# A change to a kernel

A Trainium2 kernel in raw Bass. Each change is traced through the code before it is run; then its result is given, and at the end why.

## The inputs

From the reference program:

~~~python
kernel_name = 'mk_flamingo_gated_d1_seqx_r4_4faa87'
~~~

The reference program's inputs, by name, type and shape:

~~~text
x: float32 [8, 512, 256]
ctx_1024: float32 [8, 512, 256]
g_xattn: float32 [1]
g_ffn: float32 [1]
L0_xattn_wq: float32 [256, 256]
L0_xattn_bq: float32 [256]
L0_xattn_wk: float32 [256, 256]
L0_xattn_bk: float32 [256]
L0_xattn_wv: float32 [256, 256]
L0_xattn_bv: float32 [256]
L0_xattn_wo: float32 [256, 256]
L0_xattn_bo: float32 [256]
L0_xattn_pos_bias: float32 [512, 512]
L0_xattn_gamma: float32 [256]
L0_xattn_beta: float32 [256]
L0_xattn_w1: float32 [256, 1024]
L0_xattn_b1: float32 [1024]
L0_xattn_w2: float32 [1024, 256]
L0_xattn_b2: float32 [256]
L0_ffn_W_r: float32 [256, 256]
L0_ffn_W_k: float32 [256, 256]
L0_ffn_W_v: float32 [256, 256]
L0_ffn_mu_r: float32 [256]
L0_ffn_mu_k: float32 [256]
~~~

## The kernel

This version passes the check below. Parts that the changes do not touch are left out, as marked.

~~~python
from contextlib import ExitStack
import concourse.bass as bass
from concourse import mybir
F32 = mybir.dt.float32
F32R = mybir.dt.float32r
ALU = mybir.AluOpType
ACT = mybir.ActivationFunctionType
AX_X = mybir.AxisListType.X
P = 128
BATCH = 8
T = 512
D = 256
H = 1024
BAND = 64
EPS = 1e-5
TT = T // P
DC = D // P
HC = H // P
NQ = HC // 2
PAIR = 1024
HD = 6
NU = 8
C_BQ, C_BK, C_BV, C_GAMMA, C_BETA, C_MUR, C_MUK, C_B2, C_B1 = range(0, 9 * DC, DC)
C_GX = C_B1 + HC
C_GF = C_GX + 1
NVEC = C_GF + 1
def flamingo_gated_block(nc, A_x, A_ctx, A_vec, A_rows, A_pos, A_wk, A_wq, A_wv, A_wo,
                         A_w1, A_w2, A_fk, A_fr, A_fv, out):
    ctx = ExitStack()
    with ctx:
        def sb(name, cols, dt=F32):
            return ctx.enter_context(nc.sbuf_tensor(name, [P, cols], dt))[:, :]
        def sem(name):
            return ctx.enter_context(nc.semaphore(name))
        ident = sb("ident", P)
        vec = sb("vec", NVEC)
# ... lines 37 to 39 left out
        beta_t = sb("beta_t", D)
        bo_rows = sb("bo_rows", D)
        minus_half, minus_one, eps_col = sb("minus_half", TT), sb("minus_one", TT), sb("eps_col", TT)
        unit_cols = [PAIR] * (NU - 1) + [DC * D]
        w_hi = [sb(f"w_hi{u}", unit_cols[u], F32R) for u in range(NU)]
        w_lo = [sb(f"w_lo{u}", unit_cols[u], F32R) for u in range(NU)]
        ew_hi = sb("ew_hi", TT * T, F32R)
        ew_lo = sb("ew_lo", TT * T, F32R)
        pos_nmax = sb("pos_nmax", TT)
        emb = [sb(f"emb{p}", TT * D) for p in range(2)]
        norm = sb("norm", TT * D)
        emb_hi, emb_lo = sb("emb_hi", DC * T, F32R), sb("emb_lo", DC * T, F32R)
        y = sb("y", DC * T)
        ek_t = y
        gate_q = sb("gate_q", DC * T)
        ek_hi, ek_lo = sb("ek_hi", TT * D, F32R), sb("ek_lo", TT * D, F32R)
        y_hi, y_lo = ek_hi, ek_lo
        ev_hi, ev_lo = sb("ev_hi", TT * D, F32R), sb("ev_lo", TT * D, F32R)
# ... lines 58 to 76 left out
        UNIT_STAGE = [0, 1, 0, 1, 2, 3, 2, 3]
        KINDS = ("head", "mid", "ff", "fin")
# ... lines 79 to 86 left out
        ps = ctx.enter_context(nc.psum_tensor("ps", [P, 4 * PAIR], F32))
        def bank(pair, b=0, n=512):
            o = pair * PAIR + 512 * b
            return ps[:, o:o + n]
        def pair(k):
            return ps[:, k * PAIR:(k + 1) * PAIR]
        x_landed, ctx_landed, again_landed, out_stored = sem("x_landed"), sem("ctx_landed"), sem("again_landed"), sem("out_stored")
        vec_landed, rows_landed = sem("vec_landed"), sem("rows_landed")
        unit_landed = [sem(f"unit_landed{u}") for u in range(NU)]
        pos_landed = [sem(f"pos_landed{u}") for u in range(2)]
        ident_set, const_set, dve_const, act_const = sem("ident_set"), sem("const_set"), sem("dve_const"), sem("act_const")
        w_hi_done, w_lo_done = sem("w_hi_done"), sem("w_lo_done")
        pos_masked, pos_max_done, pos_exp_done = sem("pos_masked"), sem("pos_max_done"), sem("pos_exp_done")
        pos_turned, ew_hi_done, ew_lo_done = sem("pos_turned"), sem("ew_hi_done"), sem("ew_lo_done")
# ... lines 101 to 111 left out
        ek_turned, ek_hi_done, ek_lo_done = sem("ek_turned"), sem("ek_hi_done"), sem("ek_lo_done")
        ev_done, ev_hi_done, ev_lo_done = sem("ev_done"), sem("ev_hi_done"), sem("ev_lo_done")
        den_done, num_done, recip_done, ratio_done = sem("den_done"), sem("num_done"), sem("recip_done"), sem("ratio_done")
# ... lines 115 to 117 left out
        w1_done, relu_dve_done, relu_act_done = sem("w1_done"), sem("relu_dve_done"), sem("relu_act_done")
        hid_hi_done, hid_lo_done, w2_done = sem("hid_hi_done"), sem("hid_lo_done"), sem("w2_done")
        x_beta_done, scaled_done, x1_done = sem("x_beta_done"), sem("scaled_done"), sem("x1_done")
        fin_turned, xn_t_done, delta_done = sem("fin_turned"), sem("xn_t_done"), sem("delta_done")
# ... lines 122 to 127 left out
        def after(eng, s, count):
            if not isinstance(count, int) or count > 0:
                eng.wait_ge(s, count)
        def most(count, top):
            return min(count, top) if isinstance(count, int) else count
        def has(n):
            return not isinstance(n, int) or 0 <= n < BATCH
        def f32(ap):
            return ap.bitcast(F32)
        def tile(ap, a, n=D):
            return ap[:, a * n:(a + 1) * n]
        def low(eng, dst, src, hi, ready, count, done):
            eng.wait_ge(ready, count)
            eng.tensor_tensor(dst, src, f32(hi), ALU.subtract).then_inc(done, 1)
        def hidden_low(eng, n, q):
            low(eng, hid_lo[q % 2], hid[q % 2], hid_hi[q % 2], hid_hi_done, NQ * n + q + 1, hid_lo_done)
        def xk_low(eng, n):
            low(eng, xk_lo, xk, xk_hi, xk_hi_done, n + 1, xk_lo_done)
        def xr_low(eng, n):
            low(eng, xr_lo, xr, xr_hi, xr_hi_done, n + 1, xr_lo_done)
        def sq_low(eng, n):
            low(eng, sq_lo, xk, sq_hi, sq_hi_done, n + 1, sq_lo_done)
        def make_emb(eng, n, p):
            eng.wait_ge(ctx_landed, 16 * (n + 1))
            eng.wait_ge(norm_done["head"], TT * (n + 1))
            eng.tensor_tensor(emb[p], norm, emb[p], ALU.add).then_inc(emb_done, 1)
        def delta_of(eng, n):
            eng.wait_ge(xn_t_done, n + 1)
            after(eng, out_stored, 16 * n)
            xv = xn_t.rearrange("p (c t) -> p c t", c=DC)
            eng.tensor_tensor(delta.rearrange("p (c t) -> p c t", c=DC), xv[:, :, 1:T + 1], xv[:, :, 0:T],
                              ALU.subtract).then_inc(delta_done, 1)
        def x1_of(n):
            return emb[BATCH % 2] if isinstance(n, int) and n == BATCH - 1 else x1
        def run_steps(eng, step):
            step(0, 0)
            step(1, 1)
            with eng.Fori(1, 3) as i:
                step(2 * i, 0)
                step(2 * i + 1, 1)
            for n in range(BATCH - 2, BATCH):
                step(n, n % 2)
        HP = [0, 2, 0, 1]
        block = ctx.enter_context(nc.Block())
        def rows_of(a, n):
            return a.rearrange("b (a p) d -> p b a d", p=P)[:, bass.ds(n, 1)]
        UNITS = [((A_wk, 0), (A_wq, 0)), ((A_wv, 0), (A_wo, 0)), None, None, None, None,
                 ((A_fk, 0), (A_fr, 0)), ((A_fv, 0),)]
        def load_unit(eng, u):
            dst = stage[UNIT_STAGE[u]]
            if UNITS[u] is not None:
                for k, (a, _) in enumerate(UNITS[u]):
                    eng.dma_start(dst[:, 512 * k:512 * (k + 1)].rearrange("p (c n) -> p c n", c=DC),
                                  a.rearrange("(c p) n -> p c n", p=P)).then_inc(unit_landed[u], 16)
            elif u < 4:
                eng.dma_start(dst, A_w1[(u - 2) * P:(u - 1) * P, :]).then_inc(unit_landed[u], 16)
            else:
                eng.dma_start(dst.rearrange("p (c n) -> p c n", c=4),
                              A_w2.rearrange("(c p) n -> p c n", p=P)[:, 4 * (u - 4):4 * (u - 3)]
                              ).then_inc(unit_landed[u], 16)
        def unit_count(u):
            return 16 * (len(UNITS[u]) if UNITS[u] is not None else 1)
        @block.sync
        def _(sp):
            def batch_dma(sb_tile, dram, n):
                return sb_tile.rearrange("p (b a d) -> p b a d", b=1, a=TT), rows_of(dram, n)
            def load_x(n):
                if has(n - 4) and not (isinstance(n, int) and n < 4):
                    sp.wait_ge(sq_lo_done, n - 3)
                after(sp, norm_done["head"], TT * n)
                sp.dma_start(*batch_dma(x_in, A_x, n)).then_inc(x_landed, 16)
            def load_ctx(n, p):
                after(sp, res_done, n - 1)
                after(sp, emb_done, n)
                sp.dma_start(*batch_dma(emb[p], A_ctx, n)).then_inc(ctx_landed, 16)
            def load_again(n):
                after(sp, x1_done, TT * n)
                sp.dma_start(*batch_dma(x_beta, A_x, n)).then_inc(again_landed, 16)
            def store(n):
                sp.wait_ge(out_done, n + 1)
                sp.dma_start(rows_of(out, n), out_sb.rearrange("p (b a d) -> p b a d", b=1, a=TT)).then_inc(out_stored, 16)
            load_x(0)
            sp.dma_start(vec, A_vec).then_inc(vec_landed, 16)
            load_ctx(0, 0)
            load_unit(sp, 0)
            load_x(1)
            load_ctx(1, 1)
            for u in (2, 3):
                sp.wait_ge(w_lo_done, u - 1)
                load_unit(sp, u)
            sp.wait_ge(pos_turned, 2)
            load_unit(sp, 4)
            load_unit(sp, 5)
            for u in (6, 7):
                sp.wait_ge(w_lo_done, u - 1)
                load_unit(sp, u)
            def step(i, p):
                if has(i - 1):
                    load_again(i - 1)
                if has(i + 2):
                    load_x(i + 2)
                    load_ctx(i + 2, p)
                if has(i - 2):
                    store(i - 2)
# ... lines 232 to 234 left out
            store(BATCH - 1)
            sp.wait_ge(out_stored, 16 * BATCH)
        @block.gpsimd
        def _(pool):
# ... lines 239 to 252 left out
            def add_row(ap, row, done):
                v = ap.rearrange("p (a d) -> p a d", a=TT)
                r = row.rearrange("p (o d) -> p o d", o=1).to_broadcast([P, TT, D])
                pool.tensor_tensor(v, v, r, ALU.add).then_inc(done, 1)
            def emb_plus_bo(n, p):
                pool.wait_ge(emb_turned, n + 1)
                pool.wait_ge(rows_landed, 48)
                add_row(emb[p], bo_rows, emb_bo_done)
            def x_plus_beta(n):
                pool.wait_ge(dve_const, 2)
                pool.wait_ge(again_landed, 16 * (n + 1))
                add_row(x_beta, beta_t, x_beta_done)
            def ev_low(n):
                low(pool, ev_lo, val, ev_hi, ev_hi_done, n + 1, ev_lo_done)
# ... lines 267 to 286 left out
            def step(i, p):
                a, b, d, e = i - 2, i - 1, i + 1, i + 2
                if has(a):
                    delta_of(pool, a)
                ev_low(i)
                if has(b):
                    hidden_low(pool, b, 1)
                if has(a):
                    xk_low(pool, a)
                    xr_low(pool, a)
                if has(d):
                    emb_plus_bo(d, 1 - p)
                low(pool, y_lo, y, y_hi, y_hi_done, i + 1, y_lo_done)
                if has(a):
                    sq_low(pool, a)
                if has(b):
                    hidden_low(pool, b, 2)
                stats("mid", i)
                if has(b):
                    x_plus_beta(b)
                    hidden_low(pool, b, 3)
                if has(e):
                    stats("head", e)
                if has(b):
                    stats("ff", b)
                if has(e):
                    make_emb(pool, e, p)
                hidden_low(pool, i, 0)
                if has(b):
                    stats("fin", b)
# ... lines 317 to 326 left out
        def _(dve):
# ... lines 328 to 338 left out
            def head_stats(n):
                dve.wait_ge(x_landed, 16 * (n + 1))
                row_stats("head", n, x_in)
            def emb_low(n):
                dve.wait_ge(emb_hi_done, n + 1)
                dve.tensor_tensor(emb_lo, pair(0), f32(emb_hi), ALU.subtract).then_inc(emb_lo_done, 1)
            def key_max(n):
                dve.wait_ge(k_done, n + 1)
                after(dve, kshift_done, n)
                dve.tensor_reduce(kmax, pair(1).rearrange("p (c t) -> p c t", c=DC), AX_X, ALU.max).then_inc(kmax_done, 1)
                dve.wait_ge(kmax_done, n + 1)
                after(dve, kbias_done, n)
                dve.tensor_tensor(kshift, kmax, vec[:, C_BK:C_BK + DC], ALU.add).then_inc(kshift_done, 1)
                dve.wait_ge(kshift_done, n + 1)
                after(dve, ek_done, DC * n)
                dve.tensor_tensor(kbias, vec[:, C_BK:C_BK + DC], kshift, ALU.subtract).then_inc(kbias_done, 1)
            def key_parts(n):
                dve.wait_ge(ek_hi_done, n + 1)
                dve.tensor_tensor(ek_lo, pair(0), f32(ek_hi), ALU.subtract).then_inc(ek_lo_done, 1)
                dve.wait_ge(val_done, n + 1)
                dve.tensor_tensor(val, pair(0), val, ALU.mult).then_inc(ev_done, 1)
            def unit_low(u):
                dve.wait_ge(w_hi_done, u + 1)
                n = unit_cols[u]
                dve.tensor_tensor(w_lo[u][:, :n], stage[UNIT_STAGE[u]][:, :n], f32(w_hi[u])[:, :n],
                                  ALU.subtract).then_inc(w_lo_done, 1)
            def recip(n, c):
                dve.wait_ge(den_done, DC * n + c + 1)
                if c == 0:
                    dve.wait_ge(ek_turned, n + 1)
                dve.reciprocal(tile(y, c, T), bank(1, c)).then_inc(recip_done, 1)
            def make_y(n):
                for c in range(DC):
                    dve.wait_ge(num_done, DC * n + c + 1)
                    dve.wait_ge(recip_done, DC * n + c + 1)
                    dve.tensor_tensor(tile(y, c, T), bank(2, c), tile(y, c, T), ALU.mult).then_inc(ratio_done, 1)
                dve.wait_ge(gate_q_done, n + 1)
                for c in range(DC):
                    dve.wait_ge(ratio_done, DC * n + c + 1)
                    dve.scalar_tensor_tensor(out=tile(y, c, T), in0=tile(y, c, T), scalar=vec[:, C_BV + c:C_BV + c + 1],
                                             in1=tile(gate_q, c, T), op0=ALU.add, op1=ALU.mult).then_inc(y_done, 1)
            def scale_ff(n):
                dve.wait_ge(rs_done["ff"], n + 1)
# ... lines 382 to 385 left out
                for a in range(TT):
                    dve.scalar_tensor_tensor(out=tile(x1_of(n), a), in0=tile(pair(3), a), scalar=mv["ff"][:, 2 * a:2 * a + 1],
                                             in1=gamma_t, op0=ALU.subtract, op1=ALU.mult).then_inc(scaled_done, 1)
            def finish_x1(n):
                dve.wait_ge(x_beta_done, n + 1)
                for a in range(TT):
                    dve.wait_ge(scaled_done, TT * n + a + 1)
                    dve.scalar_tensor_tensor(out=tile(x1_of(n), a), in0=tile(x1_of(n), a), scalar=rs["ff"][:, a:a + 1],
                                             in1=tile(x_beta, a), op0=ALU.mult, op1=ALU.add).then_inc(x1_done, 1)
            def ff_sum(n):
                dve.wait_ge(w2_done, NQ * (n + 1))
                after(dve, norm_done["mid"], most(TT * (n + 2), TT * BATCH))
                for c in range(DC):
                    dve.scalar_tensor_tensor(out=tile(res, c, T), in0=bank(3, c), scalar=vec[:, C_B2 + c:C_B2 + c + 1],
                                             in1=tile(a_t, c, T), op0=ALU.add, op1=ALU.add).then_inc(ff_sum_done, 1)
            def ff_stats(n):
                dve.wait_ge(ff_turned, n + 1)
                row_stats("ff", n, pair(3))
            def fin_stats(n):
                dve.wait_ge(x1_done, TT * (n + 1))
                row_stats("fin", n, x1_of(n))
            def mixed(n, dst, mu, done):
                dve.wait_ge(delta_done, n + 1)
                for c in range(DC):
                    dve.scalar_tensor_tensor(out=tile(dst, c, T), in0=tile(delta, c, T), scalar=vec[:, mu + c:mu + c + 1],
                                             in1=xn_t[:, c * (T + 1):c * (T + 1) + T], op0=ALU.mult, op1=ALU.add
                                             ).then_inc(done, 1)
            def mix_k(n):
                dve.wait_ge(norm_done["head"], most(TT * (n + 4), TT * BATCH))
                mixed(n, xk, C_MUK, xk_done)
            def mix_r(n):
                mixed(n, xr, C_MUR, xr_done)
            def square(n):
                dve.wait_ge(relu_k_done, n + 1)
                dve.tensor_tensor(xk, xk, pair(0), ALU.mult).then_inc(sq_done, 1)
# ... lines 421 to 428 left out
            def attention_sum(n, p):
                dve.wait_ge(wo_done, n + 1)
                dve.wait_ge(emb_bo_done, n + 1)
                after(dve, ff_turned, n - 1)
                dve.wait_ge(ev_lo_done, n + 1)
                dve.tensor_tensor(res, pair(2), emb[p], ALU.add).then_inc(res_done, 1)
                dve.wait_ge(res_done, n + 1)
                row_stats("mid", n, res)
            def make_a(n):
                dve.wait_ge(mid_turned, n + 1)
                after(dve, ff_sum_done, DC * n)
                for c in range(DC):
                    dve.tensor_scalar(tile(a_t, c, T), bank(2, c), vec[:, C_GAMMA + c:C_GAMMA + c + 1],
                                      vec[:, C_BETA + c:C_BETA + c + 1], ALU.mult, ALU.add).then_inc(a_done, 1)
            def a_low(n):
                dve.wait_ge(a_hi_done, DC * (n + 1))
                dve.tensor_tensor(a_lo, a_t, f32(a_hi), ALU.subtract).then_inc(a_lo_done, 1)
            def relu_half(n, q):
                j = NQ * n + q
                dve.wait_ge(w1_done, j + 1)
                after(dve, hid_lo_done, j - 1)
                dve.tensor_scalar(hid[q % 2][:, 0:512], bank(HP[q], 0), vec[:, C_B1 + 2 * q:C_B1 + 2 * q + 1], 0.0,
                                  ALU.add, ALU.max).then_inc(relu_dve_done, 1)
            dve.memset(xn_t[:, 0:1], 0.0).then_inc(const_set, 1)
            dve.memset(xn_t[:, T + 1:T + 2], 0.0).then_inc(const_set, 1)
# ... lines 454 to 458 left out
            for u in range(2):
                dve.wait_ge(pos_masked, 2 * u + 2)
                dve.tensor_reduce(pos_nmax[:, 2 * u:2 * u + 2], stage[2 + u].rearrange("p (a j) -> p a j", a=2), AX_X,
                                  ALU.max, negate=True).then_inc(pos_max_done, 1)
                if u == 0:
                    key_max(0)
            head_stats(1)
            for u in range(2):
                dve.wait_ge(ew_hi_done, u + 1)
                dve.tensor_tensor(tile(ew_lo, u, PAIR), pair(2 + u), f32(tile(ew_hi, u, PAIR)), ALU.subtract).then_inc(ew_lo_done, 1)
            key_parts(0)
            dve.wait_ge(act_const, 3)
            dve.wait_ge(rows_landed, 48)
            dve.tensor_scalar(gamma_t, gamma_t, gates[:, 0:1], None, ALU.mult).then_inc(dve_const, 1)
            dve.tensor_scalar(beta_t, beta_t, gates[:, 0:1], None, ALU.mult).then_inc(dve_const, 1)
            dve.tensor_scalar(gates[:, 1:2], gates[:, 2:3], 0.5, None, ALU.mult).then_inc(dve_const, 1)
            dve.wait_ge(dve_const, 3)
            unit_low(2)
            unit_low(3)
            def step(i, p):
                a, b, d, e = i - 2, i - 1, i + 1, i + 2
                first = isinstance(i, int) and i == 0
                recip(i, 0)
                if first:
                    unit_low(4)
                if has(a):
                    mix_k(a)
                if has(d):
                    emb_low(d)
                recip(i, 1)
                if has(a):
                    mix_r(a)
                make_y(i)
                if has(a):
                    square(a)
                if has(d):
                    key_max(d)
                if first:
                    unit_low(5)
                if has(b):
                    relu_half(b, 2)
                attention_sum(i, p)
                if first:
                    unit_low(6)
                    unit_low(7)
                if has(b):
                    relu_half(b, 3)
                if has(a):
                    finish(a)
                if has(e):
                    head_stats(e)
                if has(b):
                    ff_sum(b)
                make_a(i)
                if has(b):
                    ff_stats(b)
                a_low(i)
                if has(b):
                    scale_ff(b)
                relu_half(i, 0)
                if has(b):
                    finish_x1(b)
                    fin_stats(b)
                relu_half(i, 1)
                if has(d):
                    key_parts(d)
# ... lines 525 to 550 left out
        def _(act):
            def normalise(kind, n, src):
                if kind == "head":
                    after(act, mid_turned, n - 1)
                    after(act, emb_done, n)
                elif kind == "mid":
                    after(act, fin_turned, n - 1)
                    after(act, emb_done, most(n + 2, BATCH))
                else:
                    act.wait_ge(mid_turned, most(n + 2, BATCH))
                    act.wait_ge(emb_done, most(n + 4, BATCH))
                act.wait_ge(nmr_done[kind], n + 1)
                for a in range(TT):
                    act.activation(tile(norm, a), tile(src, a), ACT.Identity, bias=nmr[kind][:, a:a + 1],
                                   scale=rs[kind][:, a:a + 1]).then_inc(norm_done[kind], 1)
            def unit_high(u):
                act.wait_ge(unit_landed[u], unit_count(u))
                n = unit_cols[u]
                act.activation(w_hi[u][:, :n], stage[UNIT_STAGE[u]][:, :n], ACT.Copy).then_inc(w_hi_done, 1)
            def emb_high(n):
                act.wait_ge(emb_turned, n + 1)
                act.activation(emb_hi, pair(0), ACT.Copy).then_inc(emb_hi_done, 1)
            def exp_keys(n):
                act.wait_ge(kbias_done, n + 1)
                after(act, y_lo_done, n)
                for c in range(DC):
                    act.activation(tile(ek_t, c, T), bank(1, c), ACT.Exp, bias=kbias[:, c:c + 1]).then_inc(ek_done, 1)
            def keep_values(n, src=1):
                act.wait_ge(v_done, n + 1)
                after(act, ff_turned, n - 1)
                after(act, norm_done["mid"], TT * n)
                act.activation(val, pair(src), ACT.Copy).then_inc(val_done, 1)
            def tanh_q(n, src=1):
                act.wait_ge(q_done, n + 1)
                after(act, y_done, DC * n)
                for c in range(DC):
                    act.activation(tile(gate_q, c, T), bank(src, c), ACT.Tanh, bias=half_bq[:, c:c + 1], scale=0.5
                                   ).then_inc(tanh_q_done, 1)
            def sigmoid_q(n):
                act.wait_ge(tanh_q_done, DC * (n + 1))
                act.activation(gate_q, gate_q, ACT.Copy, bias=0.5, scale=0.5).then_inc(gate_q_done, 1)
            def ek_high(n):
                act.wait_ge(ek_turned, n + 1)
                after(act, wo_done, n)
                act.activation(ek_hi, pair(0), ACT.Copy).then_inc(ek_hi_done, 1)
            def ev_high(n):
                act.wait_ge(ev_done, n + 1)
                after(act, fv_done, n - 2)
                act.activation(ev_hi, val, ACT.Copy).then_inc(ev_hi_done, 1)
            def turned_copy(n):
                act.wait_ge(fin_turned, n + 1)
                after(act, xr_done, DC * n)
                act.activation(xn_t.rearrange("p (c t) -> p c t", c=DC)[:, :, 1:T + 1],
                               pair(2).rearrange("p (c t) -> p c t", c=DC), ACT.Copy).then_inc(xn_t_done, 1)
            def mixed_high(n):
                act.wait_ge(xk_done, DC * (n + 1))
                act.activation(xk_hi, xk, ACT.Copy).then_inc(xk_hi_done, 1)
            def mixed_r_high(n):
                act.wait_ge(xr_done, DC * (n + 1))
                act.activation(xr_hi, xr, ACT.Copy).then_inc(xr_hi_done, 1)
            def relu_k(n):
                act.wait_ge(fk_done, n + 1)
                act.wait_ge(xk_lo_done, n + 1)
                act.activation(xk, pair(0), ACT.Relu).then_inc(relu_k_done, 1)
            def tanh_r(n):
                act.wait_ge(fr_done, n + 1)
                act.activation(xr, pair(2), ACT.Tanh, scale=0.5).then_inc(tanh_r_done, 1)
            def square_high(n):
                act.wait_ge(sq_done, n + 1)
                act.wait_ge(num_done, most(DC * (n + 3), DC * BATCH))
                act.activation(sq_hi, xk, ACT.Copy).then_inc(sq_hi_done, 1)
            def y_high(n):
                act.wait_ge(y_done, DC * (n + 1))
                act.activation(y_hi, y, ACT.Copy).then_inc(y_hi_done, 1)
            def a_high(n):
                after(act, w1_done, NQ * n)
                for c in range(DC):
                    act.wait_ge(a_done, DC * n + c + 1)
                    act.activation(tile(a_hi, c, T), tile(a_t, c, T), ACT.Copy).then_inc(a_hi_done, 1)
            def relu_half(n, q):
                j = NQ * n + q
                act.wait_ge(w1_done, j + 1)
                after(act, hid_lo_done, j - 1)
                act.activation(hid[q % 2][:, 512:PAIR], bank(HP[q], 1), ACT.Relu,
                               bias=vec[:, C_B1 + 2 * q + 1:C_B1 + 2 * q + 2]).then_inc(relu_act_done, 1)
            def hidden_high(n, q):
                j = NQ * n + q
                after(act, w2_done, j - 1)
                act.wait_ge(relu_dve_done, j + 1)
                act.wait_ge(relu_act_done, j + 1)
                act.activation(hid_hi[q % 2], hid[q % 2], ACT.Copy).then_inc(hid_hi_done, 1)
            load_unit(act, 1)
            for u in range(2):
                act.dma_start(stage[2 + u].rearrange("p (a j) -> p a j", a=2),
                              A_pos.rearrange("(a p) j -> p a j", p=P)[:, 2 * u:2 * u + 2]).then_inc(pos_landed[u], 16)
            act.dma_start(gamma_t, A_rows[:, 0:D]).then_inc(rows_landed, 16)
            act.dma_start(beta_t, A_rows[:, D:2 * D]).then_inc(rows_landed, 16)
            act.dma_start(bo_rows, A_rows[:, 2 * D:3 * D]).then_inc(rows_landed, 16)
            act.wait_ge(vec_landed, 16)
            act.activation(half_bq, vec[:, C_BQ:C_BQ + DC], ACT.Copy, scale=0.5).then_inc(act_const, 1)
            act.activation(gates[:, 0:1], vec[:, C_GX:C_GX + 1], ACT.Tanh).then_inc(act_const, 1)
            act.activation(gates[:, 2:3], vec[:, C_GF:C_GF + 1], ACT.Tanh).then_inc(act_const, 1)
            normalise("head", 0, x_in)
            unit_high(0)
            emb_high(0)
            unit_high(1)
            for u in range(2):
                act.wait_ge(pos_max_done, u + 1)
                for a in range(2):
                    v = tile(stage[2 + u], a, T)
                    act.activation(v, v, ACT.Exp, bias=pos_nmax[:, 2 * u + a:2 * u + a + 1]).then_inc(pos_exp_done, 1)
                if u == 0:
                    exp_keys(0)
            act.wait_ge(act_const, 1)
            tanh_q(0, 2)
            keep_values(0, 3)
            for u in range(2):
                act.wait_ge(pos_turned, u + 1)
                act.activation(tile(ew_hi, u, PAIR), pair(2 + u), ACT.Copy).then_inc(ew_hi_done, 1)
            ek_high(0)
            ev_high(0)
            normalise("head", 1, x_in)
            sigmoid_q(0)
            unit_high(2)
            unit_high(3)
            def step(i, p):
                a, b, d, e = i - 2, i - 1, i + 1, i + 2
                first = isinstance(i, int) and i == 0
                if first:
                    unit_high(4)
                if has(b):
                    hidden_high(b, 1)
                if has(a):
                    mixed_high(a)
                if has(d):
                    after(act, v_done, d)
                    emb_high(d)
                if first:
                    unit_high(5)
                if has(a):
                    mixed_r_high(a)
                    relu_k(a)
                y_high(i)
                if has(a):
                    square_high(a)
                    tanh_r(a)
                if has(d):
                    exp_keys(d)
                if has(b):
                    relu_half(b, 2)
                    hidden_high(b, 2)
                if first:
                    unit_high(6)
                    unit_high(7)
                normalise("mid", i, res)
                if has(b):
                    relu_half(b, 3)
                    hidden_high(b, 3)
                a_high(i)
                if has(d):
                    tanh_q(d)
                if has(e):
                    normalise("head", e, x_in)
                relu_half(i, 0)
                hidden_high(i, 0)
                relu_half(i, 1)
                if has(d):
                    keep_values(d)
                if has(b):
                    normalise("fin", b, x1)
                if has(d):
                    ek_high(d)
                if has(b):
                    turned_copy(b)
                if has(d):
                    ev_high(d)
                    sigmoid_q(d)
            run_steps(act, step)
            a, b = BATCH - 2, BATCH - 1
            hidden_high(b, 1)
            mixed_high(a)
            relu_half(b, 2)
            hidden_high(b, 2)
            relu_half(b, 3)
            hidden_high(b, 3)
            act.wait_ge(w2_done, NQ * b + 3)
            mixed_r_high(a)
            relu_k(a)
# ... lines 739 to 748 left out
        def _(pe):
            def mm(o, s, m, start, stop):
                return pe.matmul(o, s, m, start=start, stop=stop, skip_group_check=True)
            def turn(dst, src, done):
                for c in range(DC):
                    for a in range(TT):
                        last = pe.transpose(bank(dst, c)[:, a * P:(a + 1) * P],
                                            src[:, D * a + c * P:D * a + (c + 1) * P], ident)
                last.then_inc(done, 1)
            def turn_back(dst, src, done):
                for a in range(TT):
                    for c in range(DC):
                        last = pe.transpose(tile(pair(dst), a)[:, c * P:(c + 1) * P],
                                            src[:, T * c + a * P:T * c + (a + 1) * P], ident)
                last.then_inc(done, 1)
            def unit(u, k):
                return w_hi[u][:, 512 * k:512 * (k + 1)], w_lo[u][:, 512 * k:512 * (k + 1)]
# ... lines 766 to 778 left out
            def rows_out(dst, w, act_hi, act_lo, lo_ready, lo_count, done):
                hi, lo = w
                for a in range(TT):
                    o = tile(pair(dst), a)
                    for k in range(DC):
                        s = act_hi[:, T * k + a * P:T * k + (a + 1) * P]
                        mm(o, s, tile(hi, k), a % 2 == 0 and k == 0, False)
                        mm(o, s, tile(lo, k), False, False)
                pe.wait_ge(lo_ready, lo_count)
                for a in range(TT):
                    o = tile(pair(dst), a)
                    for k in range(DC):
                        s = act_lo[:, T * k + a * P:T * k + (a + 1) * P]
                        last = mm(o, s, tile(hi, k), False, a % 2 == 1 and k == DC - 1)
                last.then_inc(done, 1)
            def relus_read(count):
                after(pe, relu_dve_done, count)
                after(pe, relu_act_done, count)
            def turn_emb(n, p):
                pe.wait_ge(emb_done, n + 1)
                after(pe, ev_done, n)
                turn(0, emb[p], emb_turned)
            def keys(n):
                pe.wait_ge(emb_hi_done, n + 1)
                after(pe, recip_done, DC * n)
                channels_out(1, unit(0, 0), emb_hi, emb_lo, emb_lo_done, n + 1, k_done)
            def queries(n, dst=1):
                if dst == 1:
                    pe.wait_ge(ek_done, DC * (n + 1))
                    relus_read(NQ * (n - 1))
                channels_out(dst, unit(0, 1), emb_hi, emb_lo, emb_lo_done, n + 1, q_done)
            def values(n, dst=1):
                if dst == 1:
                    pe.wait_ge(tanh_q_done, DC * (n + 1))
                rows_out(dst, unit(1, 0), emb_hi, emb_lo, emb_lo_done, n + 1, v_done)
            def turn_keys(n):
                pe.wait_ge(emb_lo_done, n + 1)
                relus_read(NQ * (n - 1) + 1)
                turn_back(0, ek_t, ek_turned)
            def weigh(dst, c, hi, lo, lo_ready, lo_count, done):
                for j in range(TT):
                    s = slice(D * j + c * P, D * j + (c + 1) * P)
                    mm(bank(dst, c), hi[:, s], tile(ew_hi, j, T), j == 0, False)
                    mm(bank(dst, c), hi[:, s], tile(ew_lo, j, T), False, False)
                if c == 0:
                    pe.wait_ge(lo_ready, lo_count)
                for j in range(TT):
                    s = slice(D * j + c * P, D * j + (c + 1) * P)
                    last = mm(bank(dst, c), lo[:, s], tile(ew_hi, j, T), False, j == TT - 1)
                last.then_inc(done, 1)
            def hidden(n, q):
                for b in range(2):
                    m = 2 * q + b
                    for k in range(DC):
                        for w in (w_hi, w_lo):
                            mm(bank(HP[q], b), w[2 + k][:, m * P:(m + 1) * P], tile(a_hi, k, T), k == 0 and w is w_hi, False)
                pe.wait_ge(a_lo_done, n + 1)
                for b in range(2):
                    m = 2 * q + b
                    for k in range(DC):
                        last = mm(bank(HP[q], b), w_hi[2 + k][:, m * P:(m + 1) * P], tile(a_lo, k, T), False, k == DC - 1)
                last.then_inc(w1_done, 1)
            def add_hidden(n, q):
                r = q % 2
                def w2(part, m, c):
                    o = D * (m % 4) + c * P
                    return part[4 + m // 4][:, o:o + P]
                if q == 0:
                    after(pe, scaled_done, TT * n)
                pe.wait_ge(hid_hi_done, NQ * n + q + 1)
                for c in range(DC):
                    for b in range(2):
                        for part in (w_hi, w_lo):
                            mm(bank(3, c), w2(part, 2 * q + b, c), tile(hid_hi[r], b, T),
                               q == 0 and b == 0 and part is w_hi, False)
                pe.wait_ge(hid_lo_done, NQ * n + q + 1)
                for c in range(DC):
                    for b in range(2):
                        last = mm(bank(3, c), w2(w_hi, 2 * q + b, c), tile(hid_lo[r], b, T),
                                  False, q == NQ - 1 and b == 1)
                last.then_inc(w2_done, 1)
            def turn_fin(n):
                pe.wait_ge(norm_done["fin"], TT * (n + 1))
                relus_read(most(NQ * (n + 1) + 2, NQ * BATCH))
                turn(2, norm, fin_turned)
            def ffn_k(n):
                pe.wait_ge(emb_lo_done, most(n + 4, BATCH))
                pe.wait_ge(xk_hi_done, n + 1)
                channels_out(0, unit(6, 0), xk_hi, xk_lo, xk_lo_done, n + 1, fk_done)
            def ffn_r(n):
                pe.wait_ge(ratio_done, most(DC * (n + 3), DC * BATCH))
                pe.wait_ge(xn_t_done, n + 1)
                pe.wait_ge(xr_hi_done, n + 1)
                rows_out(2, unit(6, 1), xr_hi, xr_lo, xr_lo_done, n + 1, fr_done)
            def ffn_v(n):
                pe.wait_ge(sq_hi_done, n + 1)
                relus_read(most(NQ * (n + 1) + 3, NQ * BATCH))
                rows_out(0, unit(7, 0), sq_hi, sq_lo, sq_lo_done, n + 1, fv_done)
# ... lines 877 to 886 left out
            for u in range(2):
                pe.wait_ge(*((tanh_q_done, DC) if u == 0 else (val_done, 1)))
                for b in range(2):
                    for a in range(TT):
                        j = 2 * u + b
                        last = pe.transpose(bank(2 + u, b)[:, a * P:(a + 1) * P],
                                            stage[2 + a // 2][:, T * (a % 2) + j * P:T * (a % 2) + (j + 1) * P], ident)
                last.then_inc(pos_turned, 1)
            def step(i, p):
                a, b, d = i - 2, i - 1, i + 1
                first = isinstance(i, int) and i == 0
                pe.wait_ge(ek_hi_done, i + 1)
                pe.wait_ge(val_done, i + 1)
                if first:
                    pe.wait_ge(ew_lo_done, 2)
                for c in range(DC):
                    weigh(1, c, ek_hi, ek_lo, ek_lo_done, i + 1, den_done)
                if has(d):
                    turn_emb(d, 1 - p)
                pe.wait_ge(ev_hi_done, i + 1)
                after(pe, xn_t_done, i - 1)
                for c in range(DC):
                    weigh(2, c, ev_hi, ev_lo, ev_lo_done, i + 1, num_done)
                if has(a):
                    if isinstance(a, int) and a == 0:
                        pe.wait_ge(w_lo_done, NU)
                    ffn_k(a)
                if has(d):
                    keys(d)
# ... lines 916 to 921 left out
                    hidden(b, 2)
                if has(a):
                    pe.wait_ge(tanh_r_done, a + 1)
                pe.wait_ge(y_hi_done, i + 1)
                rows_out(2, unit(1, 1), y_hi, y_lo, y_lo_done, i + 1, wo_done)
                if has(b):
                    add_hidden(b, 1)
                    pe.wait_ge(ek_done, most(DC * (b + 3), DC * BATCH))
                    pe.wait_ge(recip_done, most(DC * (b + 2), DC * BATCH))
                    hidden(b, 3)
                if has(a):
                    ffn_v(a)
                if has(b):
# ... lines 935 to 980 left out
_SHAPE = (BATCH, T, D)
def kernel(x, ctx_1024, g_xattn, g_ffn, L0_xattn_wq, L0_xattn_bq, L0_xattn_wk, L0_xattn_bk, L0_xattn_wv, L0_xattn_bv,
# ... lines 983 to 987 left out
    def columns(v):
        return np.asarray(v).reshape(-1, P).T
    vec = np.concatenate([columns(v) for v in (L0_xattn_bq, L0_xattn_bk, L0_xattn_bv, L0_xattn_gamma, L0_xattn_beta,
                                               L0_ffn_mu_r, L0_ffn_mu_k, L0_xattn_b2, L0_xattn_b1)]
                         + [np.broadcast_to(np.asarray(g).reshape(1, 1), (P, 1)) for g in (g_xattn, g_ffn)], axis=1)
    rows = np.broadcast_to(np.concatenate([np.asarray(v) for v in (L0_xattn_gamma, L0_xattn_beta, L0_xattn_bo)])[None, :],
                           (P, 3 * D))
    named = {
        "x": x, "ctx": ctx_1024, "vec": vec, "rows": rows, "pos": L0_xattn_pos_bias,
        "wk": L0_xattn_wk, "wq": L0_xattn_wq, "wv": L0_xattn_wv, "wo": L0_xattn_wo, "w1": L0_xattn_w1, "w2": L0_xattn_w2,
        "fk": np.asarray(L0_ffn_W_k).T, "fr": np.asarray(L0_ffn_W_r).T, "fv": np.asarray(L0_ffn_W_v).T,
    }
    nc = bacc.Bacc("TRN2", target_bir_lowering=False, num_devices=1)
    arrays, args = {}, []
    for name, a in named.items():
        a = np.ascontiguousarray(a)
        arrays[f"in_{name}"] = a
        args.append(nc.dram_tensor(f"in_{name}", a.shape, mybir.dt.from_np(a.dtype), kind="ExternalInput").ap())
    args.append(nc.dram_tensor("out_0", _SHAPE, F32, kind="ExternalOutput").ap())
# ... lines 1007 to 1010 left out
~~~

## The check

Each version is built for the chip and then run in the instruction-level simulator with its race detector on. The run must end, and the outputs must be finite and agree with the reference within bounds. A version can fail by a data race, a semaphore race, a deadlock, NaN or inf, wrong values, a read of memory that it has not written, or a refusal by the build. The simulator fills memory that was never written with NaN and refuses most reads of bytes that still belong to an earlier tile.

## Change 1, to the kernel above

~~~diff
--- before.py
+++ after.py
@@ -19,12 +19,16 @@
 NQ = HC // 2
 PAIR = 1024
 HD = 6
+WIN = 2 * P
+FAR = 64 + TT
 NU = 8
 C_BQ, C_BK, C_BV, C_GAMMA, C_BETA, C_MUR, C_MUK, C_B2, C_B1 = range(0, 9 * DC, DC)
 C_GX = C_B1 + HC
 C_GF = C_GX + 1
 NVEC = C_GF + 1
-def flamingo_gated_block(nc, A_x, A_ctx, A_vec, A_rows, A_pos, A_wk, A_wq, A_wv, A_wo,
+def window(j):
+    return min(max(j * P - BAND, 0), T - WIN)
+def flamingo_gated_block(nc, A_x, A_ctx, A_vec, A_rows, A_far, A_pos, A_wk, A_wq, A_wv, A_wo,
                          A_w1, A_w2, A_fk, A_fr, A_fv, out):
     ctx = ExitStack()
     with ctx:
@@ -43,8 +47,13 @@
         unit_cols = [PAIR] * (NU - 1) + [DC * D]
         w_hi = [sb(f"w_hi{u}", unit_cols[u], F32R) for u in range(NU)]
         w_lo = [sb(f"w_lo{u}", unit_cols[u], F32R) for u in range(NU)]
-        ew_hi = sb("ew_hi", TT * T, F32R)
-        ew_lo = sb("ew_lo", TT * T, F32R)
+        ew_hi = sb("ew_hi", TT * WIN, F32R)
+        ew_lo = sb("ew_lo", TT * WIN, F32R)
+        far_in = sb("far_in", 2 * TT * FAR)
+        tile_rows = sb("tile_rows", TT * FAR, F32R)
+        far_c = sb("far_c", T, F32R)
+        c_col = sb("c_col", TT)
+        sums, sums_r = sb("sums", D), sb("sums_r", D, F32R)
         pos_nmax = sb("pos_nmax", TT)
         emb = [sb(f"emb{p}", TT * D) for p in range(2)]
         norm = sb("norm", TT * D)
@@ -91,7 +100,12 @@
         def pair(k):
             return ps[:, k * PAIR:(k + 1) * PAIR]
         x_landed, ctx_landed, again_landed, out_stored = sem("x_landed"), sem("ctx_landed"), sem("again_landed"), sem("out_stored")
-        vec_landed, rows_landed = sem("vec_landed"), sem("rows_landed")
+        vec_landed, rows_landed, far_landed = sem("vec_landed"), sem("rows_landed"), sem("far_landed")
+        tile_rows_done, c_col_done, far_masked, far_turned = (sem("tile_rows_done"), sem("c_col_done"),
+                                                              sem("far_masked"), sem("far_turned"))
+        far_hi_done, far_lo_done = sem("far_hi_done"), sem("far_lo_done")
+        sums_done, sums_kept, sums_hi_done, sums_lo_done = (sem("sums_done"), sem("sums_kept"), sem("sums_hi_done"),
+                                                            sem("sums_lo_done"))
         unit_landed = [sem(f"unit_landed{u}") for u in range(NU)]
         pos_landed = [sem(f"pos_landed{u}") for u in range(2)]
         ident_set, const_set, dve_const, act_const = sem("ident_set"), sem("const_set"), sem("dve_const"), sem("act_const")
@@ -167,6 +181,8 @@
                 step(2 * i + 1, 1)
             for n in range(BATCH - 2, BATCH):
                 step(n, n % 2)
+        def ew_window(j):
+            return bank(2 + j // 2, j % 2)[:, window(j):window(j) + WIN]
         HP = [0, 2, 0, 1]
         block = ctx.enter_context(nc.Block())
         def rows_of(a, n):
@@ -210,6 +226,7 @@
             sp.dma_start(vec, A_vec).then_inc(vec_landed, 16)
             load_ctx(0, 0)
             load_unit(sp, 0)
+            sp.dma_start(far_in, A_far).then_inc(far_landed, 16)
             load_x(1)
             load_ctx(1, 1)
             for u in (2, 3):
@@ -362,6 +379,9 @@
                 n = unit_cols[u]
                 dve.tensor_tensor(w_lo[u][:, :n], stage[UNIT_STAGE[u]][:, :n], f32(w_hi[u])[:, :n],
                                   ALU.subtract).then_inc(w_lo_done, 1)
+            def sums_low(n, part):
+                dve.wait_ge(sums_hi_done, 2 * n + part + 1)
+                dve.tensor_tensor(sums_r[64:FAR], sums[64:FAR], f32(sums_r)[64:FAR], ALU.subtract).then_inc(sums_lo_done, 1)
             def recip(n, c):
                 dve.wait_ge(den_done, DC * n + c + 1)
                 if c == 0:
@@ -462,10 +482,17 @@
                                   ALU.max, negate=True).then_inc(pos_max_done, 1)
                 if u == 0:
                     key_max(0)
+            dve.wait_ge(far_landed, 16)
+            dve.wait_ge(c_col_done, 1)
+            for a in range(TT):
+                v = tile(far_in, TT + a, FAR)
+                dve.tensor_scalar(v, v, c_col[:, a:a + 1], None, ALU.mult).then_inc(far_masked, 1)
             head_stats(1)
-            for u in range(2):
-                dve.wait_ge(ew_hi_done, u + 1)
-                dve.tensor_tensor(tile(ew_lo, u, PAIR), pair(2 + u), f32(tile(ew_hi, u, PAIR)), ALU.subtract).then_inc(ew_lo_done, 1)
+            for j in range(TT):
+                dve.wait_ge(ew_hi_done, j + 1)
+                dve.tensor_tensor(tile(ew_lo, j, WIN), ew_window(j), f32(tile(ew_hi, j, WIN)), ALU.subtract).then_inc(ew_lo_done, 1)
+            dve.wait_ge(far_hi_done, 1)
+            dve.tensor_tensor(far_c[32:64], bank(1)[32:64], f32(far_c)[32:64], ALU.subtract).then_inc(far_lo_done, 1)
             key_parts(0)
             dve.wait_ge(act_const, 3)
             dve.wait_ge(rows_landed, 48)
@@ -478,7 +505,9 @@
             def step(i, p):
                 a, b, d, e = i - 2, i - 1, i + 1, i + 2
                 first = isinstance(i, int) and i == 0
+                sums_low(i, 0)
                 recip(i, 0)
+                sums_low(i, 1)
                 if first:
                     unit_low(4)
                 if has(a):
@@ -593,6 +622,17 @@
                 act.wait_ge(ek_turned, n + 1)
                 after(act, wo_done, n)
                 act.activation(ek_hi, pair(0), ACT.Copy).then_inc(ek_hi_done, 1)
+            def keep_sums(n, part):
+                k = 2 * n + part
+                act.wait_ge(sums_done, k + 1)
+                after(act, sums_lo_done, k)
+                act.activation(sums[0:FAR], bank(2, part, D)[0:FAR], ACT.Copy).then_inc(sums_kept, 1)
+                if part == 0:
+                    after(act, num_done, DC * n)
+                else:
+                    act.wait_ge(den_done, DC * (n + 1))
+                act.wait_ge(sums_kept, k + 1)
+                act.activation(sums_r[0:FAR], sums[0:FAR], ACT.Copy).then_inc(sums_hi_done, 1)
             def ev_high(n):
                 act.wait_ge(ev_done, n + 1)
                 after(act, fv_done, n - 2)
@@ -661,13 +701,18 @@
                     act.activation(v, v, ACT.Exp, bias=pos_nmax[:, 2 * u + a:2 * u + a + 1]).then_inc(pos_exp_done, 1)
                 if u == 0:
                     exp_keys(0)
+            act.activation(c_col, pos_nmax, ACT.Exp).then_inc(c_col_done, 1)
             act.wait_ge(act_const, 1)
             tanh_q(0, 2)
             keep_values(0, 3)
-            for u in range(2):
-                act.wait_ge(pos_turned, u + 1)
-                act.activation(tile(ew_hi, u, PAIR), pair(2 + u), ACT.Copy).then_inc(ew_hi_done, 1)
+            for j in range(TT):
+                act.wait_ge(pos_turned, j // 2 + 1)
+                act.activation(tile(ew_hi, j, WIN), ew_window(j), ACT.Copy).then_inc(ew_hi_done, 1)
+            act.wait_ge(far_turned, 1)
+            act.activation(far_c[0:FAR], bank(1)[0:FAR], ACT.Copy).then_inc(far_hi_done, 1)
             ek_high(0)
+            act.activation(tile_rows, far_in[:, 0:TT * FAR], ACT.Copy).then_inc(tile_rows_done, 1)
+            keep_sums(0, 0)
             ev_high(0)
             normalise("head", 1, x_in)
             sigmoid_q(0)
@@ -680,11 +725,12 @@
                     unit_high(4)
                 if has(b):
                     hidden_high(b, 1)
-                if has(a):
-                    mixed_high(a)
                 if has(d):
                     after(act, v_done, d)
                     emb_high(d)
+                keep_sums(i, 1)
+                if has(a):
+                    mixed_high(a)
                 if first:
                     unit_high(5)
                 if has(a):
@@ -723,6 +769,7 @@
                 if has(b):
                     turned_copy(b)
                 if has(d):
+                    keep_sums(d, 0)
                     ev_high(d)
                     sigmoid_q(d)
             run_steps(act, step)
@@ -815,17 +862,32 @@
                 pe.wait_ge(emb_lo_done, n + 1)
                 relus_read(NQ * (n - 1) + 1)
                 turn_back(0, ek_t, ek_turned)
-            def weigh(dst, c, hi, lo, lo_ready, lo_count, done):
+            def near(dst, c, part, ew, first=False):
                 for j in range(TT):
-                    s = slice(D * j + c * P, D * j + (c + 1) * P)
-                    mm(bank(dst, c), hi[:, s], tile(ew_hi, j, T), j == 0, False)
-                    mm(bank(dst, c), hi[:, s], tile(ew_lo, j, T), False, False)
-                if c == 0:
-                    pe.wait_ge(lo_ready, lo_count)
-                for j in range(TT):
-                    s = slice(D * j + c * P, D * j + (c + 1) * P)
-                    last = mm(bank(dst, c), lo[:, s], tile(ew_hi, j, T), False, j == TT - 1)
-                last.then_inc(done, 1)
+                    o = bank(dst, c)[:, window(j):window(j) + WIN]
+                    for w in ew:
+                        mm(o, part[:, D * j + c * P:D * j + (c + 1) * P], tile(w, j, WIN),
+                           first and j == 0 and w is ew[0], False)
+            def weigh(n, part, dst, hi, lo, lo_ready, done):
+                near(dst, 0, hi, (ew_hi, ew_lo), True)
+                if part == 0:
+                    after(pe, xn_t_done, n - 1)
+                o = bank(2, part, D)[0:FAR]
+                for p in (hi, lo):
+                    if p is lo:
+                        pe.wait_ge(lo_ready, n + 1)
+                    for j in range(TT):
+                        last = mm(o, tile(tile_rows, j, FAR), tile(p, j), p is hi and j == 0, p is lo and j == TT - 1)
+                last.then_inc(sums_done, 1)
+                near(dst, 0, lo, (ew_hi,))
+                if part == 1:
+                    pe.wait_ge(sums_kept, 2 * (n + 1))
+                near(dst, 1, hi, (ew_hi, ew_lo), True)
+                near(dst, 1, lo, (ew_hi,))
+                pe.wait_ge(sums_hi_done, 2 * n + part + 1)
+                pe.wait_ge(sums_lo_done, 2 * n + part + 1)
+                for c in range(DC):
+                    mm(bank(dst, c), sums_r[0:FAR, c * P:(c + 1) * P], far_c[0:FAR], False, True).then_inc(done, 1)
             def hidden(n, q):
                 for b in range(2):
                     m = 2 * q + b
@@ -892,21 +954,27 @@
                         last = pe.transpose(bank(2 + u, b)[:, a * P:(a + 1) * P],
                                             stage[2 + a // 2][:, T * (a % 2) + j * P:T * (a % 2) + (j + 1) * P], ident)
                 last.then_inc(pos_turned, 1)
+            pe.wait_ge(far_masked, TT)
+            for a in range(TT):
+                last = pe.transpose(bank(1)[0:FAR, a * P:(a + 1) * P], tile(far_in, TT + a, FAR), ident)
+            last.then_inc(far_turned, 1)
             def step(i, p):
                 a, b, d = i - 2, i - 1, i + 1
                 first = isinstance(i, int) and i == 0
                 pe.wait_ge(ek_hi_done, i + 1)
                 pe.wait_ge(val_done, i + 1)
                 if first:
-                    pe.wait_ge(ew_lo_done, 2)
-                for c in range(DC):
-                    weigh(1, c, ek_hi, ek_lo, ek_lo_done, i + 1, den_done)
+                    pe.wait_ge(ew_lo_done, TT)
+                    pe.wait_ge(tile_rows_done, 1)
+                    pe.wait_ge(far_lo_done, 1)
+                weigh(i, 0, 1, ek_hi, ek_lo, ek_lo_done, den_done)
                 if has(d):
                     turn_emb(d, 1 - p)
                 pe.wait_ge(ev_hi_done, i + 1)
-                after(pe, xn_t_done, i - 1)
-                for c in range(DC):
-                    weigh(2, c, ev_hi, ev_lo, ev_lo_done, i + 1, num_done)
+                pe.wait_ge(sums_kept, 2 * i + 1)
+                weigh(i, 1, 2, ev_hi, ev_lo, ev_lo_done, num_done)
+                if has(b):
+                    add_hidden(b, 1)
                 if has(a):
                     if isinstance(a, int) and a == 0:
                         pe.wait_ge(w_lo_done, NU)
@@ -925,7 +993,6 @@
                 pe.wait_ge(y_hi_done, i + 1)
                 rows_out(2, unit(1, 1), y_hi, y_lo, y_lo_done, i + 1, wo_done)
                 if has(b):
-                    add_hidden(b, 1)
                     pe.wait_ge(ek_done, most(DC * (b + 3), DC * BATCH))
                     pe.wait_ge(recip_done, most(DC * (b + 2), DC * BATCH))
                     hidden(b, 3)
@@ -992,8 +1059,14 @@
                          + [np.broadcast_to(np.asarray(g).reshape(1, 1), (P, 1)) for g in (g_xattn, g_ffn)], axis=1)
     rows = np.broadcast_to(np.concatenate([np.asarray(v) for v in (L0_xattn_gamma, L0_xattn_beta, L0_xattn_bo)])[None, :],
                            (P, 3 * D))
+    far = np.zeros((P, 2, TT, FAR), np.float32)
+    for j in range(TT):
+        outside = (np.arange(T) < window(j)) | (np.arange(T) >= window(j) + WIN)
+        for k in range(3):
+            far[:, 0, j, 32 * k + j] = 1
+            far[:, 1, :, 32 * k + j] = outside.reshape(TT, P).T
     named = {
-        "x": x, "ctx": ctx_1024, "vec": vec, "rows": rows, "pos": L0_xattn_pos_bias,
+        "x": x, "ctx": ctx_1024, "vec": vec, "rows": rows, "far": far.reshape(P, -1), "pos": L0_xattn_pos_bias,
         "wk": L0_xattn_wk, "wq": L0_xattn_wq, "wv": L0_xattn_wv, "wo": L0_xattn_wo, "w1": L0_xattn_w1, "w2": L0_xattn_w2,
         "fk": np.asarray(L0_ffn_W_k).T, "fr": np.asarray(L0_ffn_W_r).T, "fv": np.asarray(L0_ffn_W_v).T,
     }
~~~

### Trace

1. The diff, hunk by hunk.
- Constants: WIN=256, FAR=68, `window(j)` = 0, 64, 192, 256; new argument A_far.
- SBUF: `ew_hi`/`ew_lo` shrink to 1024 columns each; new far_in, tile_rows, far_c, c_col, sums, sums_r.
- Eleven-odd lines of semaphores: far_landed, tile_rows_done, c_col_done, far_masked, far_turned, far_hi/lo_done, sums_done/kept/hi_done/lo_done.
- `ew_window(j)`: pairs 2 and 3. SP: one far_in load.
- DVE: `sums_low`, far masking, windowed ew_lo, far_c low rows, two `sums_low` calls per step.
- ACT: `keep_sums`, c_col, windowed ew_hi, far_c, tile_rows, `mixed_high` moved later.
- PE: `near` and `weigh` replace the full sum, with sums in bank(2, part); far transposes in bank(1); `add_hidden(b, 1)` moved earlier; the xn_t_done wait moved into `weigh`.
- Host: the `far` array.

2. Space. The ew pair gives back 2·1024·4 = 8192 bytes per partition. The additions are (544+272+512+4+256+256)·4 = 7376 bytes. The total falls, so nothing overflows here.

3. Window algebra. Does a window hold the band? Keys 128..255 (j=1) with reach at most 64 need only queries within 64..319, and the window is 64..319. All 512 columns are covered. Outside the band the weight must be exp(0 − max). The masking code is left out; under zero masking, `c_col = Exp(pos_nmax)` is exactly that value. `outside.reshape(TT, P).T` puts query a·128+p at partition p, tile a, matching `c_col[:, a:a + 1]`.

4. The rows of the correction. Rows j, 32+j and 64+j of sums hold the same tile sum. far_c holds hi at 0..31 and 64..67, and the remainder at 32..63. sums_r holds hi at 0..63 and the remainder at 64..67. The product is hi·hi + hi·lo + lo·hi. The other rows are written as zeros by the transpose and the matmul over 0:68, so no unwritten byte is read.

5. Accumulation flags. `first and j == 0 and w is ew[0]` starts once per bank. The Trainium skill's PSUM page says first_mm clears the bits of the whole 2 KiB bank, and later matmuls overwrite where the bit is clear and add where set. Window j=1 adds on 64..255 and overwrites 256..319. Sums use bank(2, part), never the bank of the open group: part 0 has dst 1; part 1 has bank(2,0) open while sums go to bank(2,1), then `sums_kept, 2 * (n + 1)` precedes the start there. The groups do not disturb each other.

6. Operands. `sums_r[64:FAR]` has both inputs and output starting at 64; `far_c[32:64]` starts at 32 in both memories. GpSimd touches no PSUM. The 68-row contraction has matching partitions 0..67, and outputs fit one bank. Nothing illegal is visible.

7. Setup. The far transposes write bank(1) after `far_masked, TT`. DVE reaches that after c_col_done, which ACT raises after `exp_keys(0)`; `key_max(0)` is earlier on DVE. The old readers of bank(1,0) are ordered. Den at i=0 starts after `far_lo_done, 1`, itself after ACT's far_hi_done. Sums at i=0 start in bank(2,0) after `ew_lo_done, TT`, so the ew readers are finished.

8. sums and sums_r reuse. For k=2n+part ACT waits sums_lo_done k before rewriting sums. For sums_r it waits num_done 2n (part 0) or den_done 2(n+1) (part 1), so the matmuls reading the old contents have completed. For n=1, part 0: sums_lo_done 2, num_done 2. DVE waits sums_hi_done k+1. PE waits both hi and lo. Each increment comes from one engine, so no count is ambiguous.

9. Could the new waits form a cycle? Step 0: ACT `tile_rows` precedes `keep_sums(0, 0)`; PE sums need ek_lo_done 1 from `key_parts(0)`, which needs ek_hi_done and val_done, both earlier on ACT. DVE then runs `unit_low(2)`, `unit_low(3)` before `sums_low(0, 0)`; ACT reaches `unit_high(3)` without needing den_done. Middle step i=4: ACT ends step 3 with `turned_copy(2)`, then `keep_sums(4, 0)`; PE needs xn_t_done 3, already issued by that copy. `keep_sums(4, 1)` follows `emb_high(5)`, whose turn_emb follows den. Pool's `ev_low(4)` needs ev_hi_done 5. `sums_low(4, 1)` sits after `recip(4, 0)` and before `emb_low(5)`, and neither feeds num. At i=7 `has(d)` is false and part 0 was kept at the end of step 6. No cycle appears.

10. `add_hidden(b, 1)` earlier: it needs hid_hi_done 4b+2, raised by ACT at the top of step i, and hid_lo_done 4b+2 from Pool just after `ev_low(i)`. Order q=0,1,2,3 into pair 3 stays as long as q=0 sits in the left-out tail of the previous step. This closes on the printed waits.

11. Pair 2 before the new, earlier write. Previously bank(2,0) was first written in a step after `pe.wait_ge(ev_hi_done, i + 1)`. Now `o = bank(2, part, D)[0:FAR]` is written in part 0, after `ek_hi_done, i + 1`, `val_done, i + 1` and `after(pe, xn_t_done, n - 1)`. Who read pair 2 last?
For i ≥ 2: `turn_fin(i-2)` waits relus_read(4(i−1)+2), covering `hidden(i-1, 1)` in `HP[1]` = pair 2, and xn_t_done i−1 covers the copy out. Ordered.
For i=1: xn_t_done count is 0, so no wait, and there is no turn_fin(−1). The last reader of bank(2,0) is DVE `relu_half(0, 1)`, which reads `bank(HP[q], 0)` and raises relu_dve_done to 2.

12. Does any wait before that sums matmul at i=1 imply relu_dve_done 2? ek_hi_done 2 comes from ACT `ek_high(1)`, after ACT's own `relu_half(0, 1)` on bank(2,1), not DVE's. val_done 2 comes from `keep_values(1)`, waiting v_done and norm_done. ACT's last look at relu_dve_done is `hidden_high(0, 0)`, count 1. `turn_keys(1)` has relus_read(1); `queries(1)` has relus_read(0). `hidden_high(0, 1)`, the first to need count 2, is in ACT step 1, and PE has not waited on it. DVE's next instruction, `key_parts(1)`, raises ek_lo_done 2, but PE waits for that at `if p is lo`, after the four hi matmuls. The old ev_hi_done 2 did imply it: ev_high needs ev_done, raised by DVE after the relu. The removed order is not replaced in the printed lines.

13. The pair is therefore DVE reading bank(2,0), all partitions, against PE writing bank(2,0)[0:68] with a start flag, on separate engines. The PSUM page calls for a semaphore guard by bank × quadrant, and here none is printed. The tail of PE's step is left out; a relus_read(2) there would close it, which cannot be seen.

14. Weighing. Space, algebra, flags and wait cycles close. The one open place is the first sums write of step 1 into bank(2,0), with DVE's relu of hidden quarter 1 of batch 0 unordered before it. In time the relu is probably finished, so values would be right, but a race detector goes by order. The forecast is a data race, held back by the unseen PE tail.

Verdict before the run: it fails with a data race (chance of passing: 39 in 100).

### Result

The version failed with a data race.

~~~text
PsumBankConflict: PSUM bank conflict (core 0): PE WRITE(ps) and the earlier DVE READ(ps) both use PSUM bank 4, partitions 0-31, and nothing orders them: the earlier instruction is DVE instruction #85 and engine PE is only synchronized with DVE instructions through #84.
Prior Instruction I-778 : DVE TensorScalarPtr wait:S[w1_done]>=2 out=[dt.float32@hid1_set:[[1024, 128], [1, 512]]] in=[dt.float32@ps_set+2048:[[4096, 128], [1, 512]], dt.float32@vec_set+18:[[26, 128], [1, 1]], 0] op0=AluOpType.add reverse0=False op1=AluOpType.max reverse1=False apply_transpose=False is_tensor_scalar_addr=False is_scalar_tensor_tensor=False is_tensor_tensor_scan=False negate_second_output=False  update:S[relu_dve_done]++1
Current Instruction I-2694 :  PE Matmult out=[dt.float32@ps_set+2048:[[4096, 68], [1, 256]]] in=[dt.float32r@ek_hi_set:[[1024, 128], [1, 256]], dt.float32r@tile_rows_set:[[272, 128], [1, 68]]] start_tensor_calc=True stop_tensor_calc=False tile_size=(128, 128) tile_position=(0, 0) 
~~~

## Trying a fix

Steps 11 to 13 found this fault. DVE instruction #85 is `relu_half(0, 1)`, which raises `relu_dve_done` to 2, and the PE write is the first sums matmul of batch 1, in bank 4, `bank(2, 0)`. That write needs `relus_read(NQ * (n - 1) + 2)` before it.

~~~diff
--- before.py
+++ after.py
@@ -872,4 +872,5 @@
                 near(dst, 0, hi, (ew_hi, ew_lo), True)
                 if part == 0:
+                    relus_read(NQ * (n - 1) + 2)
                     after(pe, xn_t_done, n - 1)
                 o = bank(2, part, D)[0:FAR]
~~~

At batch 1 the wait asks for 2, exactly the increment of #85; at batch 0 the count is negative and no wait is made. Both relus of quarter 1 need only hidden products that PE issued a step earlier, so no cycle appears. Later relus of that batch follow `hidden(b, 2)`, behind this wait, so the count stays clear. The remaining risk is a second fault hidden by this one, perhaps in the omitted tails or the window arithmetic. Chance of passing: 75 in 100.

The patched version passed the check.

The pass confirms that count 2 closes the reported pair; the patched version was not run on a chip. The patch cures the fault. It takes away any overlap of DVE's relu with the first sums; the fault itself is the missing order. The half of `relus_read` that waits for `relu_act_done` adds nothing at batch 1, because `ek_hi_done` 2 already follows ACT's relu; a wait for `relu_dve_done` alone would order the reported pair. "need only hidden products" is false: `after(eng, hid_lo_done, j - 1)` also asks for the previous batch's low parts. "that PE issued a step earlier" guesses at PE's left-out tail. The check found no second fault.

## Why change 1 failed

Before the change, bank(2,0) was first written in this step after `ev_hi_done` 2. That follows `ev_done` 2, which DVE raises after the relu. The change puts the first sums matmul ahead of that wait, and its own `after(pe, xn_t_done, n - 1)` has count 0 at batch 1.

Two engines on one bank and quadrant need an order. The Trainium skill's PSUM page says an actual overlap raises an error and mostly corrupts the read. The order is missing on a chip too; whether the accesses overlap there is not run.

The trace in hindsight. The forecast of a data race was right, and steps 11 and 12 decided it.

Step 1 is false in "Eleven-odd lines of semaphores": eleven new semaphores stand on six added lines. This does not touch the cause.

Step 13 rested on the left-out tail of PE's step, where a `relus_read(2)` might have stood; the message settles that none orders the pair. Steps 10 and 11 rested on the same tail, for the places of q=0 and of `turn_fin`. Step 14's "the relu is probably finished" is a guess that no run shows. The patched version's pass fits the closed doubts on wait cycles, flags and operands in the simulator.

To carry over. When a PSUM access moves ahead of a wait it used to follow, list every access of another engine to that bank and quadrant that the wait ordered, reads and writes alike, and evaluate the waits that remain at every trip, the first ones included. A count such as `n - 1` is 0 at n=1 and guards nothing there.
